# A change to a kernel

A Trainium2 kernel in raw Bass. Each change is traced through the code before it is run; then its result is given, and at the end why.

## The inputs

The reference program's inputs, by name, type and shape:

~~~text
L0_attn_x: float32 [8, 256, 128]
L0_attn_wq: float32 [128, 128]
L0_attn_wk: float32 [128, 128]
L0_attn_wv: float32 [128, 128]
L0_attn_wgq: float32 [128, 64]
L0_attn_wgk: float32 [128, 64]
L0_attn_wgv: float32 [128, 64]
L0_attn_r_out_w: float32 [64, 128]
L0_attn_gate_local_w: float32 [16, 8]
L0_attn_gate_remote_w: float32 [16, 8]
L0_attn_w_out: float32 [128, 128]
L0_ffn_Wg: float32 [128, 8]
L0_ffn_bg: float32 [8]
L0_ffn_W1: float32 [8, 128, 512]
L0_ffn_b1: float32 [8, 512]
L0_ffn_W2: float32 [8, 512, 128]
L0_ffn_b2: float32 [8, 128]
L0_c: float32 [8, 128]
L0_wmod: float32 [128, 768]
L1_attn_Wq: float32 [128, 128]
L1_attn_Wk: float32 [128, 128]
L1_attn_Wv: float32 [128, 128]
L1_attn_Wo: float32 [128, 128]
L1_ffn_w_gate: float32 [352, 128]
L1_ffn_w_up: float32 [352, 128]
L1_ffn_w_down: float32 [128, 352]
L1_c: float32 [8, 128]
L1_wmod: float32 [128, 768]
~~~

## The kernel

This version passes the check below. Parts that the changes do not touch are left out, as marked.

~~~python
from contextlib import ExitStack
import concourse.bass as bass
from concourse import mybir
ALU = mybir.AluOpType
ACT = mybir.ActivationFunctionType
BF16 = mybir.dt.bfloat16
F32 = mybir.dt.float32
I32 = mybir.dt.int32
AX = mybir.AxisListType.X
P = 128
C = 128
B = 8
T = 2
H = 16
HD = 8
# ... lines 16 to 19 left out
FH = 352
# ... lines 21 to 23 left out
K_ID = 0
K_LOC0 = K_ID + 128
K_LAT = K_LOC0 + 2 * 64
K_LOC1 = K_LAT + 2 * 64
K_Q0 = K_LOC1 + 2 * 128
K_Q1 = K_Q0 + 128
K_S = K_Q1 + 256
# ... lines 31 to 38 stand in the diff
    eng.wait_ge(sem, value)
def settle(eng):
    eng.nop(nofuse=True)
class Chain:
    def __init__(self, eng, sem, start=0):
        self.eng, self.sem, self.n, self.it, self.per = eng, sem, start, None, 0
    def __call__(self, ins):
        ins.then_inc(self.sem, 1)
        self.n += 1
        self.eng.wait_ge(self.sem, self.n if self.it is None else self.it * self.per + self.n)
# ... lines 49 to 51 left out
    def leave(self, first, trips):
        took = self.n + first * self.per - self.at
        assert took == self.per, (self.sem, took, self.per)
        self.n = self.at + trips * self.per
        self.it = None
def has(b, lo, hi):
    return not isinstance(b, int) or lo <= b < hi
# ... lines 59 to 74 left out
def setup(nc, io, m, loads):
    with ExitStack() as ctx:
        def sb(name, shape, dt=F32):
            return ctx.enter_context(nc.sbuf_tensor(name, shape, dt))
        def sem(name):
            return ctx.enter_context(nc.semaphore(name))
        c_sb = sb("c_sb", [B, 2, C])
        c_exp = sb("c_exp", [B, 2, C])
        c_sig = sb("c_sig", [B, 2, C])
        c_silu = sb("c_silu", [B, 2, C])
        cT = sb("cT", [P, 2, B])
        wmod = [sb(f"wmod{i}", [P, 6 * C]) for i in range(2)]
        mod8 = sb("mod8", [B, 2, 6 * C])
        gsgn = sb("gsgn", [B, 2, 2, C])
        gabs = sb("gabs", [B, 2, 2, C])
        wqT0 = sb("wqT0", [P, C])
        gcol = sb("gcol", [P, 2])
        G = sb("G", [P, 2, H])
# ... lines 93 to 101 stand in the diff
        @block.sync
# ... lines 103 to 145 stand in the diff
            nc.gpsimd.memset(m["hT"][:], 0.0)
            nc.gpsimd.memset(m["mhalf"][:], -0.5)
            for k in range(2):
                nc.gpsimd.memset(m["V"][k][:], 0.0)
                last = nc.gpsimd.memset(m["GV"][k][:], 0.0)
            link(last)
            link(nc.gpsimd.memset(m["ones"][:], 1.0))
            link(nc.gpsimd.memset(m["wraw1"][96:128, :, 2, :], 0.0))
            for r in range(2):
                for k in range(2):
                    nc.gpsimd.memset(m["V0"][k][64 * r:64 * r + 64, :, :, 9 * r + 8:9 * r + 9], 1.0)
                    last = nc.gpsimd.memset(m["GV"][k][64 * r:64 * r + 64, :, 9 * r + 8:9 * r + 9], 1.0)
                link(last)
        @block.vector
        def _(dve):
            link = Chain(dve, s_chain)
            dve.wait_ge(s_exp, 1)
            link(nc.vector.tensor_scalar_add(c_sig[:], c_exp[:], 1.0))
            link(nc.vector.reciprocal(c_exp[:], c_sig[:]))
# ... lines 165 to 178 stand in the diff
            link(nc.vector.tensor_scalar_add(sg, sg, -1.0))
# ... lines 180 to 199 stand in the diff
            nc.vector.tensor_copy(m["w1T"][:], ps[6][:, 128:512].rearrange("p (w f) -> p w f", w=3))
            dve.wait_ge(s_pe, 7)
            nc.vector.tensor_copy(m["b1T"][:], ps[7][:, 0:E * HC]).then_inc(s_dve, 1)
# ... lines 203 to 243 stand in the diff
    J = P // W
    KW = 2 * W
    FR = P // J
    NP = C // FR
    NU = 6 if L0 else 8
    NT = NU // T
    scale = float(HD) ** -0.5
    JOBS = ([(0, "V1", 0), (0, "T", 1), (1, "K", 1), (1, "RT", -1), (2, "Q0", 1), (2, "R", -1), (3, "Q1", 1), (3, "GA", 1),
             (4, "V0", 1), (4, "CT", -1), (5, "GB", 1), (5, "Y", -1)] if L0 else
            [(0, "T", 1), (1, "K", 1), (2, "Q0", 1), (3, "CT", -1), (4, "V0", 1), (5, "Y", -1)])
    NAMES = [name for _, name, _ in JOBS]
    GATE = (0, 2) if L0 else (6, 1)
    with ExitStack() as ctx:
        def sb(name, shape, dt=F32):
            return ctx.enter_context(nc.sbuf_tensor(f"a{layer}_{name}", shape, dt))
        def pb(name):
            return ctx.enter_context(nc.psum_tensor(f"a{layer}_{name}", [P, 512], F32))
        def sem(name):
            return ctx.enter_context(nc.semaphore(f"a{layer}_{name}"))
# ... lines 263 to 273 left out
        Osel = sb("Osel", [P, T, H, 9])
        coef = sb("coef", [P, 2, T, H])
# ... lines 276 to 278 left out
        if L0:
# ... lines 280 to 284 left out
            gz = [sb(f"gz{k}", [P, 2, T, H]) for k in range(2)]
# ... lines 286 to 290 left out
        hT, Qbd, V, GV, con, identb, modT, x = (m[k] for k in ["hT", "Qbd", "V0" if L0 else "V1", "GV", "con", "identb", "modT", "x"])
        wk, wv = (m["wk0"][:], m["wv0"][:]) if L0 else (m["w1T"][:, 0, :], m["w1T"][:, 1, :])
        wo = m["wo0"][:] if L0 else m["w1T"][:, 2, :]
        WqD = m["WqD0" if L0 else "WqD1"]
        gates_b = m["gates0"] if L0 else m["rows1"]
        ident = con[:, K_ID:K_ID + 128]
# ... lines 297 to 301 left out
        filled = {name: sem(f"{name}_filled") for name in NAMES}
        read = {name: sem(f"{name}_read") for name in NAMES}
        s_scores, s_shift, s_prob, s_tr, s_pT, s_pv, s_oev = [sem(n) for n in [
            "scores_ready", "shifted", "probs_ready", "probs_transposed", "pT_ready", "pv_done", "O_read"]]
        NOE = NU if L0 else T
        s_mv, s_rstd, s_xn, s_pool4, s_rem, s_comb, s_x, s_loc, s_h2, s_coef = [sem(n) for n in [
            "stats_ready", "rstd_ready", "xn_ready", "pooled_ready", "rem_ready", "comb_ready", "x_updated",
            "local_done", "windows_ready", "coef_ready"]]
        s_ones, s_dch, s_pch = sem("ones_set"), sem("dve_chain"), sem("pool_chain")
        block = ctx.enter_context(nc.Block())
# ... lines 312 to 316 left out
        def kind(u):
            return u % NT == 1, (u % NT) // 2
        @block.gpsimd
        def _(pool):
            link = Chain(pool, s_pch)
            link.per_pair = 2 * (2 + L0)
            def rstd_of(b):
# ... lines 324 to 329 left out
                nc.gpsimd.tensor_tensor(shift[:], rstd[:], negmean[:], ALU.mult).then_inc(s_rstd, 1)
# ... lines 331 to 348 left out
            def slot(b, k, par):
# ... lines 350 to 354 left out
                if L0 and k == 3 and has(b - 1, 0, B):
                    pool.wait_ge(s_coef, b)
                    wait(pool, s_comb, b - 1)
                    nc.gpsimd.tensor_tensor(local[:].rearrange("p t (h d) -> p (t h) d", d=HD),
                                            Osel[:, :, :, 0:8].rearrange("p t h d -> p (t h) d"),
                                            coef[:, 0].rearrange("p t h -> p (t h)").unsqueeze(2).to_broadcast([P, T * H, HD]),
                                            ALU.mult).then_inc(s_loc, 1)
# ... lines 362 to 377 left out
        def _(dve):
# ... lines 379 to 389 left out
            def spread_q(b, par, name):
                bank = bank_of[name]
# ... lines 392 to 399 left out
            def latents(b, par):
                bank = bank_of["GB"]
# ... lines 402 to 410 left out
            def softmax_shift(n, u, slot_of):
# ... lines 412 to 417 left out
                nc.vector.tensor_tensor(prob[:, slot_of, :].rearrange("p (h k) -> p h k", h=heads), s3,
                                        mx.unsqueeze(2).to_broadcast([P, heads, 512 // heads]), ALU.subtract).then_inc(s_shift, 1)
            def read_o(n, b, u):
                t = u // NT
                if not L0:
# ... lines 423 to 425 left out
                    for j in range(J):
                        o = bankO[t][W * j:W * j + W, 0:H * 18].rearrange("p (h j e) -> p h j e", j=J, e=9)[:, :, j, :]
# ... lines 428 to 430 left out
                lat, g = kind(u)
                dve.wait_ge(s_pv, n + 1)
                if lat:
# ... lines 434 to 436 left out
                    nc.vector.tensor_tensor(rem[:, t, :].rearrange("p (h d) -> p h d", d=HD), o[:, :, 0:8],
                                            recl[:].unsqueeze(2).to_broadcast([P, LATH, HD]), ALU.mult).then_inc(s_oev, 1)
# ... lines 439 to 445 left out
            def combine(b, par):
                dve.wait_ge(s_oev, NOE * (b + 1))
                if not L0:
                    link(nc.vector.reciprocal(coef[:, 0], Osel[:, :, :, 8]))
                    nc.vector.tensor_tensor(comb[:].rearrange("p t (h d) -> p (t h) d", d=HD),
                                            Osel[:, :, :, 0:8].rearrange("p t h d -> p (t h) d"),
                                            coef[:, 0].rearrange("p t h -> p (t h)").unsqueeze(2).to_broadcast([P, T * H, HD]),
                                            ALU.mult).then_inc(s_comb, 1)
# ... lines 454 to 456 left out
                nc.vector.scalar_tensor_tensor(coef[:, 0], gz[par][:, 0], 1.0, Osel[:, :, :, 8], ALU.add, ALU.mult)
                link(nc.vector.tensor_scalar_add(coef[:, 1], gz[par][:, 1], 1.0))
                nc.vector.reciprocal(coef[:], coef[:]).then_inc(s_coef, 1)
            def scale_remote(b):
                dve.wait_ge(s_coef, b + 1)
                dve.wait_ge(filled["R"], b + 1)
                wait(dve, s_comb, b)
                nc.vector.tensor_tensor(remote[:].rearrange("p t (h d) -> p t h d", d=HD),
# ... lines 465 to 470 stand in the diff
                                        gates_b[:, b, 0:C].unsqueeze(1).to_broadcast([P, T, C]), ALU.mult).then_inc(read["Y"], 1)
            def slot(b, k, par):
                if k == GATE[0] and has(b - GATE[1], 0, B):
                    gate_y(b - GATE[1])
                n, ub, u, _ = near(b, k, 0)
                if has(ub, 0, B):
                    softmax_shift(n, u, (NU * par + u) % 4)
                if k == 2 and has(b - 1, 0, B):
                    combine(b - 1, 1 - par)
                if L0 and k == 3 and has(b - 1, 0, B):
                    scale_remote(b - 1)
                n2, ub2, u2, _ = near(b, k, 2)
# ... lines 483 to 495 left out
        @block.scalar
        def _(act):
            def normalise(b):
                act.wait_ge(s_rstd, b + 1)
                wait(act, filled["T"], b)
                for t in range(T):
                    last = nc.scalar.activation(xn[:, t, :], x[:, T * b + t, :], ACT.Identity, bias=shift[:, t:t + 1],
                                                scale=rstd[:, t:t + 1])
                last.then_inc(s_xn, 1)
            def evacuate(b, par, name):
                bank = bank_of[name]
                act.wait_ge(filled[name], b + 1)
                if name == "T":
                    if L0:
                        wait(act, s_pool4, b)
                    last = nc.scalar.activation(hT[:, PAD:PAD + T * P], bank[:, 0:T * P], ACT.Identity,
                                                bias=modT[:, layer, 0, bass.ds(b, 1)], scale=modT[:, layer, 1, bass.ds(b, 1)])
                elif name == "K":
                    for s in range(4):
                        last = nc.scalar.activation(Km[par][:, :, s, :], bank[:].rearrange("p (g k) -> p g k", k=KW), ACT.Copy,
                                                    scale=con[:, K_S + s:K_S + s + 1])
                elif name[0] == "V" and L0:
                    half = int(name[1])
                    for r in range(2):
                        last = nc.scalar.copy(
                            V[par][64 * r:64 * r + 64, 4 * half:4 * half + 4, :, 9 * r:9 * r + 8],
                            bank[64 * r:64 * r + 64, :].rearrange("p (w a r d) -> p w a r d", w=4, r=2, d=HD)[:, :, :, r, :])
                elif name == "V0":
                    last = nc.scalar.copy(V[par].rearrange("p w h e -> p (w h) e")[:, :, 0:8],
                                          bank[:].rearrange("p (g d) -> p g d", d=HD))
                elif name == "GA":
                    nc.scalar.activation(GQT[par][:], bank[0:64, 0:256].rearrange("p (t q) -> p t q", t=T), ACT.Copy, scale=scale)
                    wait(act, s_coef, b - 1)
                    last = nc.scalar.activation(gz[par][:], bank[:, 256:320].rearrange("p (t a h) -> p a t h", t=T, a=2), ACT.Exp,
                                                scale=-1.0)
# ... lines 531 to 535 left out
            def slot(b, k, par):
                if k == 0 and has(b + 1, 0, B):
                    normalise(b + 1)
                n1, ub1, u1, _ = near(b, k, 1)
                if has(ub1, 0, B):
                    act.wait_ge(s_tr, n1 + 1)
                    wait(act, s_pv, n1 - 1)
                    nc.scalar.copy(pT[:, u1 % 2, :], bankT[u1 % 2][:]).then_inc(s_pT, 1)
                if has(b, 0, B):
                    n, _, u, _ = near(b, k, 0)
                    r = (NU * par + u) % 4
                    act.wait_ge(s_shift, n + 1)
                    nc.scalar.activation(prob[:, r, :], prob[:, r, :], ACT.Exp).then_inc(s_prob, 1)
# ... lines 549 to 556 left out
        def _(pe):
            def bank_free(b, i):
                if not isinstance(b, int):
                    q = (i - 2) % len(JOBS)
                    _, name, db = JOBS[q]
                    pe.wait_ge(read[name], b + db + (1 if q < i else 0))
                    return
                for q in range(i % 2, len(JOBS), 2):
                    _, name, db = JOBS[q]
                    if q != i:
                        wait(pe, read[name], max(0, min(B, b + db + (1 if q < i else 0))))
            def job(b, name):
                bank = bank_of[name]
# ... lines 570 to 596 left out
                    nc.tensor.matmul(bank[0:64, 0:NLAT], m["wgk"][:], pool4[:, 0, :], start=True, stop=True)
                    last = nc.tensor.matmul(bank[:, 64:128], pool4[:].rearrange("p a n -> p (a n)"), m["wgv"][:],
                                            start=True, stop=True)
                elif name == "GA":
                    nc.tensor.matmul(bank[0:64, 0:256], m["wgq"][:], hT[:, PAD:PAD + T * P], start=True, stop=True)
                    for t in range(T):
                        last = nc.tensor.matmul(bank[:, 256 + 32 * t:288 + 32 * t], hT[:, PAD + P * t:PAD + P * t + P], m["WG"][:],
                                                start=True, stop=True)
# ... lines 605 to 612 left out
                        last = nc.tensor.matmul(bank[:, C * t:C * t + C], remT[:, t, :], m["rout"][:], start=True, stop=True)
# ... lines 614 to 622 left out
            def scores(n, b, u, par):
# ... lines 624 to 632 left out
                bank = bankS[u % 2]
# ... lines 634 to 659 left out
            def values(n, b, u, par):
# ... lines 661 to 671 left out
                for i in range(4):
# ... lines 673 to 675 left out
                    elif L0:
# ... lines 677 to 682 left out
            def slot(b, k, par):
                todo = [(i, name, b + db) for i, (at, name, db) in enumerate(JOBS) if at == k]
# ... lines 685 to 699 left out
def build(nc, io, out):
    with ExitStack() as ctx:
        def sb(name, shape, dt=F32):
            return ctx.enter_context(nc.sbuf_tensor(name, shape, dt))
        m = {
            "con": sb("con", [P, K_END]), "identb": sb("identb", [P, P], BF16), "maskb": sb("maskb", [P, K_Q0 - K_LOC0], BF16),
            "x": sb("x", [P, B * T, C]), "modT": sb("modT", [P, 2, 6, B]),
            "gates0": sb("gates0", [P, B, 2 * C]), "rows1": sb("rows1", [P, B, 4 * C]),
            "wq0": sb("wq0", [P, C]), "wk0": sb("wk0", [P, C]), "wv0": sb("wv0", [P, C]), "wo0": sb("wo0", [P, C]),
            "wgq": sb("wgq", [P, 64]), "wgk": sb("wgk", [P, 64]), "wgv": sb("wgv", [P, 64]), "rout": sb("rout", [64, C]),
            "WG": sb("WG", [P, 32]), "WqD0": sb("WqD0", [P, 4, 4, 32]), "WqD1": sb("WqD1", [P, 2, 2, 64]),
            "w1T": sb("w1T", [P, 3, C]), "b1T": sb("b1T", [P, E * HC]),
            "w1": sb("w1", [P, E, HC * P]), "w2": sb("w2", [P, E * HC, C]), "wg": sb("wg", [P, E]), "bg": sb("bg", [1, E]),
            "b2": sb("b2", [E, C]), "wraw1": sb("wraw1", [P, 2, 3, C]), "wraw2": sb("wraw2", [P, FH]),
            "hT": sb("hT", [P, PAD + T * P + PAD]), "ones": sb("ones", [1, P]), "mhalf": sb("mhalf", [P, 2]),
            "Qbd": [sb(f"Qbd{k}", [P, 4, T, P]) for k in range(2)],
            "V": [sb(f"V{k}", [P, 8 * 8 * 18]) for k in range(2)],
            "GV": [sb(f"GV{k}", [P, 4, 18]) for k in range(2)],
# ... lines 718 to 731 stand in the diff
        def pb(name):
            return ctx.enter_context(nc.psum_tensor(f"e_{name}", [P, 512], F32))
        def sem(name):
            return ctx.enter_context(nc.semaphore(f"e_{name}"))
        stats, mv, veps, rstd = sb("stats", [P, T, 6]), sb("mv", [P, T, 2]), sb("veps", [P, T]), sb("rstd", [P, T])
# ... lines 737 to 746 left out
        bankH = [pb(f"H{c}") for c in range(HC)]
        bankY = [pb("Y0"), pb("Y1")]
        bankF = pb("F")
        x, con, modT = m["x"], m["con"], m["modT"]
        ident = con[:, K_ID:K_ID + 128]
        s_hid, s_gelu, s_y, s_acc, s_ff, s_fe, s_mv, s_rstd, s_xn, s_lg, s_ex, s_sel, s_x, s_dch, s_pch = [sem(n) for n in [
            "hidden_ready", "gelu_done", "y_ready", "accumulated", "front_filled", "front_read", "stats_ready", "rstd_ready",
            "xn_ready", "logits_ready", "exp_ready", "weights_ready", "x_updated", "dve_chain", "pool_chain"]]
        NF = 4
# ... lines 756 to 761 stand in the diff
            link.per_pair = 4
            def rstd_of(b):
                pool.wait_ge(s_mv, b + 1)
                settle(pool)
                link(nc.gpsimd.tensor_scalar_add(veps[:], mv[:, :, 1], 1e-5))
                nc.gpsimd.tensor_tensor(rstd[:], veps[:], m["mhalf"][:, 0:T], ALU.pow).then_inc(s_rstd, 1)
            def update(b, par):
                pool.wait_ge(s_acc, E * (b + 1))
                wait(pool, s_x, b)
                link(nc.gpsimd.tensor_tensor(yg[:], acc[par][:], m["gates0"][:, b, C:2 * C].unsqueeze(1).to_broadcast([P, T, C]),
                                             ALU.mult))
                xt = x[:, bass.ds(T * b, T), :]
                nc.gpsimd.tensor_tensor(xt, xt, yg[:], ALU.add).then_inc(s_x, 1)
            def slot(b, k, par):
                if k == 0 and has(b, 1, B + 1):
                    update(b - 1, 1 - par)
# ... lines 778 to 783 stand in the diff
        @block.vector
        def _(dve):
            link = Chain(dve, s_dch)
            link.per_pair = 2 * 13
# ... lines 788 to 796 left out
            def normalise(b):
                dve.wait_ge(s_rstd, b + 1)
                wait(dve, s_ff, NF * (b - 1) + 1)
                for t in range(T):
                    last = nc.vector.tensor_scalar(xn[:, t, :], x[:, T * b + t, :], mv[:, t, 0:1], rstd[:, t:t + 1],
                                                   ALU.subtract, ALU.mult)
                last.then_inc(s_xn, 1)
            def logits(b):
                dve.wait_ge(s_ff, NF * b + job["G"] + 1)
                l3 = bankF[:, 0:T * E].rearrange("p (t e) -> p t e", t=T)
                link(nc.vector.tensor_reduce(top[:], l3, AX, ALU.max))
                nc.vector.tensor_tensor(lg[:], l3, top[:].unsqueeze(2).to_broadcast([P, T, E]), ALU.subtract).then_inc(s_fe, 1)
            def select(b, par):
# ... lines 810 to 812 left out
                link(nc.vector.tensor_tensor(prb[:], ex[:], tot[:].unsqueeze(2).to_broadcast([P, T, E]), ALU.mult))
                other = prb[:].unsqueeze(2).to_broadcast([P, T, E, E])
                own = prb[:].unsqueeze(3).to_broadcast([P, T, E, E])
# ... lines 816 to 819 left out
                link(nc.vector.tensor_tensor(eq2, eq2, con[:, K_TRI:K_TRI + E * E].unsqueeze(1).to_broadcast(flat), ALU.mult))
                link(nc.vector.tensor_tensor(gt2, gt2, eq2, ALU.add))
                link(nc.vector.tensor_reduce(rank[:], gt[:], AX, ALU.add))
                link(nc.vector.scalar_tensor_tensor(prb[:], rank[:], 1.5, prb[:], ALU.is_lt, ALU.mult))
# ... lines 824 to 826 left out
                nc.vector.tensor_tensor(sel[par][:], prb[:], tot[:].unsqueeze(2).to_broadcast([P, T, E]), ALU.mult).then_inc(s_sel, 1)
# ... lines 828 to 858 left out
        def _(act):
            def feed_h(b, par):
                act.wait_ge(s_ff, NF * b + 1)
                nc.scalar.activation(hTe[par][:], bankF[:, 0:T * P], ACT.Identity,
                                     bias=modT[:, 0, 3, bass.ds(b, 1)], scale=modT[:, 0, 4, bass.ds(b, 1)]).then_inc(s_fe, 1)
            def gelu(n, e, par):
                wait(act, s_y, n - 1)
                for c in range(HC):
                    act.wait_ge(s_hid, HC * n + c + 1)
                    nc.scalar.activation(hid[e % 2][:, c, :], bankH[c][:, 0:T * P], ACT.Gelu_apprx_tanh,
                                         bias=m["b1T"][:, HC * e + c:HC * e + c + 1]).then_inc(s_gelu, 1)
            def fronts_of(b, k, par):
                if k == 1:
                    feed_h(b, par)
                if k == 3:
                    act.wait_ge(s_fe, NF * b + job["G"] + 1)
                    wait(act, s_sel, b)
                    nc.scalar.activation(ex[:], lg[:], ACT.Exp).then_inc(s_ex, 1)
                if k == 5:
                    act.wait_ge(s_ff, NF * b + job["ST"] + 1)
                    nc.scalar.copy(selT[:], bankF[0:E, 0:T * P]).then_inc(s_fe, 1)
                if k == 6:
                    act.wait_ge(s_ff, NF * b + job["B2"] + 1)
                    wait(act, s_acc, E * (b - 1) + 1)
                    nc.scalar.copy(b2s[:], bankF[:, 0:T * C].rearrange("p (t c) -> p t c", t=T)).then_inc(s_fe, 1)
            def slot(b, k, par):
                e, nb = (k + 1) % E, b + (k + 1) // E
                if has(nb, 0, B):
                    gelu(E * b + k + 1, e, par)
                if has(b, 0, B - 1):
                    fronts_of(b + 1, k, 1 - par)
            def prologue():
                for k in (1, 3, 5, 6):
                    fronts_of(0, k, 0)
                gelu(0, 0, 0)
            run(act, E, slot, prologue, ahead=0, after=1)
        @block.tensor
        def _(pe):
# ... lines 897 to 942 left out
            def prologue():
                pe.wait_ge(loads["ffn"], 16 * 5)
# ... lines 945 to 951 left out
class Chain2:
    def __init__(self, eng, sem, per_pair):
        self.eng, self.sem, self.n, self.it, self.per, self.per_pair = eng, sem, 0, None, 0, per_pair
    def mark(self, ins):
        ins.then_inc(self.sem, 1)
        self.n += 1
    def meet(self):
        self.eng.wait_ge(self.sem, self.n if self.it is None else self.it * self.per + self.n)
    enter, leave = Chain.enter, Chain.leave
class Quantiser:
    STEPS = 7
    def __init__(self, nc, ctx, name, n):
        def sb(s, shape):
            return ctx.enter_context(nc.sbuf_tensor(f"{name}_{s}", shape, F32))
# ... lines 966 to 968 left out
        self.scaled, self.rounded, self.done, self.chain = (ctx.enter_context(nc.semaphore(f"{name}_{s}"))
                                                            for s in ("scaled", "rounded", "quantised", "chain"))
    def step(self, k, i, chain, src3):
# ... lines 972 to 982 left out
        elif k == 3:
            v.scalar_tensor_tensor(self.v[:].rearrange("p (g k) -> p g k", k=16), src3, TIE,
                                   self.rs[:].unsqueeze(2).to_broadcast(blocks), ALU.mult, ALU.mult).then_inc(self.scaled, 1)
# ... lines 986 to 994 left out
    def rescale(self, eng, v, i, out):
        eng.wait_ge(self.rounded, i + 1)
        v.tensor_tensor(out.rearrange("p (g k) -> p g k", k=16), self.grid[:].rearrange("p (g k) -> p g k", k=16),
                        self.sc[:].unsqueeze(2).to_broadcast([P, self.n // 16, 16]), ALU.mult).then_inc(self.done, 1)
def quant_ffn(nc, m, loads, out):
    with ExitStack() as ctx:
        def sb(name, shape, dt=F32):
            return ctx.enter_context(nc.sbuf_tensor(f"q_{name}", shape, dt))
        def sem(name):
            return ctx.enter_context(nc.semaphore(f"q_{name}"))
# ... lines 1005 to 1022 left out
        x, con, rows = m["x"], m["con"], m["rows1"]
        ident = con[:, K_ID:K_ID + 128]
        (s_wT, s_wTe, s_xT, s_xTe, s_gu, s_sg, s_u, s_uT, s_uTe, s_y, s_yg, s_x, s_mv, s_rstd, s_xn, s_h, s_out, s_dch,
         s_pch) = [sem(n) for n in ["w_transposed", "w_ready", "x_transposed", "xT_ready", "gate_up_ready", "silu_ready", "u_ready",
                                    "u_transposed", "uT_ready", "y_ready", "yg_ready", "x_updated", "stats_ready", "rstd_ready",
                                    "xn_ready", "h_ready", "stored", "dve_chain", "pool_chain"]]
        block = ctx.enter_context(nc.Block())
        @block.sync
        def _(sp):
            for b in range(B):
                sp.wait_ge(s_x, b + 2)
                sp.dma_start(out[b].rearrange("(t p) f -> p t f", p=P), x[:, T * b:T * b + T, :]).then_inc(s_out, 16)
            sp.wait_ge(s_out, 16 * B)
        @block.gpsimd
        def _(pool):
            link = Chain(pool, s_pch)
            link.per_pair = 2 * 3
            def rstd_of(b):
                pool.wait_ge(s_mv, b + 1)
                wait(pool, s_xn, b)
                settle(pool)
                nc.gpsimd.tensor_scalar_mul(negmean[:], mv[:, :, 0], -1.0)
                link(nc.gpsimd.tensor_scalar_add(veps[:], mv[:, :, 1], 1e-5))
                link(nc.gpsimd.tensor_tensor(rstd[:], veps[:], m["mhalf"][:, 0:T], ALU.pow))
                nc.gpsimd.tensor_tensor(shift[:], rstd[:], negmean[:], ALU.mult).then_inc(s_rstd, 1)
            def modulate(b):
                pool.wait_ge(s_xn, b + 1)
                link(nc.gpsimd.tensor_tensor(xm[:], xn[:], rows[:, b, 2 * C:3 * C].unsqueeze(1).to_broadcast([P, T, C]), ALU.mult))
                wait(pool, qx.scaled, b)
                nc.gpsimd.tensor_tensor(h[:], xm[:], rows[:, b, C:2 * C].unsqueeze(1).to_broadcast([P, T, C]), ALU.add)\
                    .then_inc(s_h, 1)
            def slot(after, k, par):
                b = after - 1
                if has(b, 0, B - 3):
                    rstd_of(b + 3)
                    modulate(b + 3)
                if has(b, 0, B):
                    wait(pool, s_uT, b)
                    qu.rescale(pool, nc.gpsimd, b, uq[:])
                if has(b, 1, B + 1):
                    pool.wait_ge(s_yg, b)
                    xt = x[:, bass.ds(T * (b - 1), T), :]
                    nc.gpsimd.tensor_tensor(xt, xt, yg[:], ALU.add).then_inc(s_x, 1)
            def prologue():
                nc.gpsimd.memset(yg[:], 0.0).then_inc(s_x, 1)
                for b in range(3):
                    rstd_of(b)
                    modulate(b)
            run(pool, 1, slot, prologue, [link], -1, 2)
        @block.vector
        def _(dve):
# ... lines 1074 to 1118 left out
            def prologue():
                stats_of(0)
                dve.wait_ge(loads["q"], 16 * 5)
# ... lines 1122 to 1133 left out
        def _(act):
            def normalise(b):
                act.wait_ge(s_rstd, b + 1)
                wait(act, s_h, b)
                for t in range(T):
                    last = nc.scalar.activation(xn[:, t, :], x[:, T * b + t, :], ACT.Identity, bias=shift[:, t:t + 1],
                                                scale=rstd[:, t:t + 1])
                last.then_inc(s_xn, 1)
            def move_x(b):
                act.wait_ge(s_xT, b + 1)
                nc.scalar.copy(hqT[:], bankX[:, 0:T * P].rearrange("p (t q) -> p t q", t=T)).then_inc(s_xTe, 1)
            def silu(b):
                act.wait_ge(s_gu, b + 1)
                nc.scalar.activation(sg[:], guv[:, :, 0, 0:FH], ACT.Silu).then_inc(s_sg, 1)
            def slot(after, k, par):
                b = after - 1
                if has(b, 0, B - 1):
                    move_x(b + 1)
                if has(b, 0, B - 3):
                    normalise(b + 3)
                if has(b, 0, B - 1):
                    silu(b + 1)
                if has(b, 0, B):
                    act.wait_ge(s_uT, b + 1)
                    nc.scalar.copy(uT[:, 0:2], bankU[0][:].rearrange("p (c t q) -> p c t q", c=2, t=T))
                    nc.scalar.copy(uT[0:96, 2], bankU[1][0:96, 0:T * P].rearrange("p (t q) -> p t q", t=T)).then_inc(s_uTe, 1)
            def prologue():
                for b in range(2):
                    normalise(b)
                act.wait_ge(s_wT, 1)
                for a in range(2):
                    nc.scalar.copy(wguT[:, a, :], bankU[a][:, 0:3 * P])
                nc.scalar.copy(wdT[:, 0:2, :], bankX[:, 0:2 * P].rearrange("p (c q) -> p c q", c=2))
                nc.scalar.copy(wdT[0:96, 2, :], bankX[0:96, 2 * P:3 * P]).then_inc(s_wTe, 1)
                move_x(0)
                normalise(2)
                silu(0)
            run(act, 1, slot, prologue, ahead=-1, after=2)
        @block.tensor
        def _(pe):
            def gate_up(b):
                pe.wait_ge(qx.done, b + 1)
                for t in range(T):
                    last = nc.tensor.transpose(bankX[:, P * t:P * t + P], hq[:, C * t:C * t + C], ident)
                last.then_inc(s_xT, 1)
                pe.wait_ge(s_xTe, b + 1)
                wait(pe, s_u, b)
                for t in range(T):
                    for a in range(2):
                        last = nc.tensor.matmul(guv[:, t, a, 0:FH], hqT[:, t, :], wguT[:, a, 0:FH], start=True, stop=True)
                last.then_inc(s_gu, 1)
            def down(b):
                pe.wait_ge(qu.done, b + 1)
                for c, (at, w) in enumerate(FCH):
                    for t in range(T):
                        out = bankU[c // 2][0:w, 256 * (c % 2) + P * t:256 * (c % 2) + P * t + P]
                        last = nc.tensor.transpose(out, uq[:, FH * t + at:FH * t + at + w], ident)
                last.then_inc(s_uT, 1)
                pe.wait_ge(s_uTe, b + 1)
                wait(pe, s_yg, b)
                for t in range(T):
                    for c, (at, w) in enumerate(FCH):
                        last = nc.tensor.matmul(bankY[:, C * t:C * t + C], uT[0:w, c, t, :], wdT[0:w, c, :], start=c == 0, stop=c == 2)
                last.then_inc(s_y, 1)
            def slot(after, k, par):
                b = after - 1
                if has(b, 0, B - 1):
                    gate_up(b + 1)
                if has(b, 0, B):
                    down(b)
            def prologue():
                pe.wait_ge(qw1.done, 1)
                pe.wait_ge(qw2.done, 1)
                for a in range(2):
                    for c in range(3):
                        nc.tensor.transpose(bankU[a][:, P * c:P * c + P], wq[:, 3 * C * a + C * c:3 * C * a + C * c + C], ident)
                for c, (at, w) in enumerate(FCH):
                    last = nc.tensor.transpose(bankX[0:w, P * c:P * c + P], wdq[:, at:at + w], ident)
                last.then_inc(s_wT, 1)
                pe.wait_ge(s_wTe, 1)
                gate_up(0)
            run(pe, 1, slot, prologue, ahead=-1, after=2)
def constants(np):
    k = np.zeros((P, K_END), np.float32)
# ... lines 1218 to 1226 left out
    for t in range(T):
        k[:, K_LOC0 + 64 * t:K_LOC0 + 64 * t + 64] = window(32, t)
# ... lines 1229 to 1231 left out
    s = np.float32(HD) ** -0.5
    k[:, K_Q0:K_Q0 + 128] = (row // 32 == q // 32) * s
    for g in range(2):
        k[:, K_Q1 + 128 * g:K_Q1 + 128 * g + 128] = ((row // 64 == q // 64) & (row % 64 // 32 == g)) * s
    k[:, K_S:K_S + 4] = row % 32 // 8 == np.arange(4)[None, :]
# ... lines 1237 to 1244 stand in the diff
        "L0_ffn_W2", "L0_ffn_b2", "L0_c", "L0_wmod", "L1_attn_Wq", "L1_attn_Wk", "L1_attn_Wv", "L1_attn_Wo", "L1_ffn_w_gate",
        "L1_ffn_w_up", "L1_ffn_w_down", "L1_c", "L1_wmod"]
def kernel(**inputs):
    import numpy as np
    import concourse.bacc as bacc
    from concourse.bass_utils import run_bass_kernel_spmd
    nc = bacc.Bacc("TRN2", target_bir_lowering=False, num_devices=1)
    arrays, io = {}, {}
    for name in _INS:
        a = np.ascontiguousarray(inputs[name])
        arrays[f"in_{name}"] = a
        io[name] = nc.dram_tensor(f"in_{name}", a.shape, mybir.dt.from_np(a.dtype), kind="ExternalInput").ap()
    arrays["constants"] = constants(np)
    io["constants"] = nc.dram_tensor("constants", (P, K_END), F32, kind="ExternalInput").ap()
    out = nc.dram_tensor("out", (B, T * P, C), F32, kind="ExternalOutput").ap()
    build(nc, io, out)
    r = run_bass_kernel_spmd(nc, [arrays], core_ids=[0])
    return r.results[0]["out"]
~~~

## The check

Each version is built for the chip and then run in the instruction-level simulator with its race detector on. The run must end, and the outputs must be finite and agree with the reference within bounds. A version can fail by a data race, a semaphore race, a deadlock, NaN or inf, wrong values, a read of memory that it has not written, or a refusal by the build. The simulator fills memory that was never written with NaN and refuses most reads of bytes that still belong to an earlier tile.

## Change 1, to the kernel above

~~~diff
--- before.py
+++ after.py
@@ -31,8 +31,8 @@
 K_GK = K_S + 4
 K_H = K_GK + 8
 K_TRI = K_H + 16
-K_SEL = K_TRI + 64
-K_END = K_SEL + 8 * 128
+K_END = K_TRI + 64
+MODT = [(0, 0), (0, 1), (0, 3), (0, 4), (1, 0), (1, 1)]
 def wait(eng, sem, value):
     if isinstance(value, int) and value <= 0:
         return
@@ -93,9 +93,9 @@
         wraw = sb("wraw", [P, 4, C])
         b1row = sb("b1row", [E * HC, C])
         ps = [ctx.enter_context(nc.psum_tensor(f"su{i}", [P, 512], F32)) for i in range(8)]
-        s_small, s_c, s_wm, s_w0, s_exp, s_pe, s_dve, s_act, s_chain, s_ev, s_pool = [
-            sem(n) for n in ["ld_const", "ld_c", "ld_wmod", "ld_w", "c_exp_done", "pe_filled", "dve_done",
-                             "act_done", "dve_chain", "bank_empty", "pool_done"]]
+        s_con, s_c, s_wm, s_wq, s_w0, s_w1, s_exp, s_pe, s_dve, s_chain, s_pool, s_mod = [
+            sem(n) for n in ["ld_const", "ld_c", "ld_wmod", "ld_wq0", "ld_w0", "ld_w1", "c_exp_done", "pe_filled", "dve_done",
+                             "dve_chain", "pool_done", "mod_stored"]]
         con = m["con"]
         ident = con[:, K_ID:K_ID + 128]
         block = ctx.enter_context(nc.Block())
@@ -103,43 +103,43 @@
         def _(sp):
             sp.dma_start(c_sb[:, 0, :], io["L0_c"]).then_inc(s_c, 16)
             sp.dma_start(c_sb[:, 1, :], io["L1_c"]).then_inc(s_c, 16)
-            sp.dma_start(con[:], io["constants"]).then_inc(s_small, 16)
+            sp.dma_start(con[:], io["constants"]).then_inc(s_con, 16)
             sp.dma_start(wmod[0][:], io["L0_wmod"]).then_inc(s_wm, 16)
+            sp.dma_start(wmod[1][:], io["L1_wmod"]).then_inc(s_wm, 16)
             sp.dma_start(m["x"][:], io["L0_attn_x"].rearrange("b (t p) f -> p (b t) f", p=P)).then_inc(loads["x"], 16)
-            sp.dma_start(m["wq0"][:], io["L0_attn_wq"]).then_inc(s_w0, 16)
-            sp.dma_start(gcol[:, 0:1], io["L0_attn_gate_local_w"].rearrange("h (d a) -> (h d) a", a=1)).then_inc(s_w0, 16)
-            sp.dma_start(gcol[:, 1:2], io["L0_attn_gate_remote_w"].rearrange("h (d a) -> (h d) a", a=1)).then_inc(s_w0, 16)
             sp.dma_start(m["wk0"][:], io["L0_attn_wk"]).then_inc(s_w0, 16)
             sp.dma_start(m["wv0"][:], io["L0_attn_wv"]).then_inc(s_w0, 16)
-            sp.dma_start(m["wgq"][:], io["L0_attn_wgq"]).then_inc(s_w0, 16)
-            sp.dma_start(m["wgk"][:], io["L0_attn_wgk"]).then_inc(s_w0, 16)
-            sp.dma_start(m["wgv"][:], io["L0_attn_wgv"]).then_inc(s_w0, 16)
-            sp.dma_start(m["rout"][:], io["L0_attn_r_out_w"]).then_inc(s_w0, 16)
-            sp.dma_start(m["wo0"][:], io["L0_attn_w_out"]).then_inc(s_w0, 16)
-            sp.dma_start(b1row[:], io["L0_ffn_b1"].rearrange("e (c p) -> (e c) p", p=P)).then_inc(s_w0, 16)
-            sp.wait_ge(s_w0, 16 * 15)
+            for i, n in enumerate(["Wq", "Wk", "Wv", "Wo"]):
+                sp.dma_start(wraw[:, i, :], io["L1_attn_" + n]).then_inc(s_w1, 16)
+            sp.dma_start(b1row[:], io["L0_ffn_b1"].rearrange("e (c p) -> (e c) p", p=P)).then_inc(s_w1, 16)
+            sp.wait_ge(s_dve, 4)
+            sp.dma_start(m["mod_dram"], mod8[:]).then_inc(s_mod, 16)
+            sp.wait_ge(s_mod, 16)
+            rows = m["mod_dram"].rearrange("b l (a j c) -> b l a j c", a=2, j=3)
+            for a in range(2):
+                sp.dma_start(m["gates0"][:, :, C * a:C * a + C], rows[:, 0, a, 2, :].unsqueeze(0).to_broadcast([P, B, C]))\
+                    .then_inc(loads["rows"], 16)
+            sp.dma_start(m["rows1"][:], m["mod_dram"][:, 1, 2 * C:6 * C].unsqueeze(0).to_broadcast([P, B, 4 * C]))\
+                .then_inc(loads["rows"], 16)
             sp.wait_ge(loads["x"], 16)
         @block.scalar
         def _(act):
-            act.dma_start(wmod[1][:], io["L1_wmod"]).then_inc(s_wm, 16)
-            for i, n in enumerate(["Wq", "Wk", "Wv", "Wo"]):
-                act.dma_start(wraw[:, i, :], io["L1_attn_" + n]).then_inc(s_w0, 16)
+            act.dma_start(m["wq0"][:], io["L0_attn_wq"]).then_inc(s_wq, 16)
+            act.dma_start(gcol[:, 0:1], io["L0_attn_gate_local_w"].rearrange("h (d a) -> (h d) a", a=1)).then_inc(s_wq, 16)
+            act.dma_start(gcol[:, 1:2], io["L0_attn_gate_remote_w"].rearrange("h (d a) -> (h d) a", a=1)).then_inc(s_wq, 16)
+            act.wait_ge(s_c, 32)
+            nc.scalar.activation(c_exp[:], c_sb[:], ACT.Exp, scale=-1.0).then_inc(s_exp, 1)
+            act.dma_start(m["wgq"][:], io["L0_attn_wgq"]).then_inc(s_w0, 16)
+            act.dma_start(m["wgk"][:], io["L0_attn_wgk"]).then_inc(s_w0, 16)
+            act.dma_start(m["wgv"][:], io["L0_attn_wgv"]).then_inc(s_w0, 16)
+            act.dma_start(m["rout"][:], io["L0_attn_r_out_w"]).then_inc(s_w0, 16)
+            act.dma_start(m["wo0"][:], io["L0_attn_w_out"]).then_inc(s_w0, 16)
             act.dma_start(m["w1"][:], io["L0_ffn_W1"].rearrange("e f n -> f e n")).then_inc(loads["ffn"], 16)
             act.dma_start(m["w2"][:], io["L0_ffn_W2"].rearrange("e (c p) f -> p (e c) f", p=P)).then_inc(loads["ffn"], 16)
             act.dma_start(m["wg"][:], io["L0_ffn_Wg"]).then_inc(loads["ffn"], 16)
             act.dma_start(m["bg"][:], io["L0_ffn_bg"].rearrange("(a e) -> a e", a=1)).then_inc(loads["ffn"], 16)
             act.dma_start(m["b2"][:], io["L0_ffn_b2"]).then_inc(loads["ffn"], 16)
-            for i, n in enumerate(["w_gate", "w_up"]):
-                act.dma_start(m["wraw1"][:, i, 0:2, :], io["L1_ffn_" + n][0:256, :].rearrange("(k p) f -> p k f", p=P)).then_inc(loads["q"], 16)
-                act.dma_start(m["wraw1"][0:96, i, 2, :], io["L1_ffn_" + n][256:FH, :]).then_inc(loads["q"], 16)
-            act.dma_start(m["wraw2"][:], io["L1_ffn_w_down"]).then_inc(loads["q"], 16)
-            act.wait_ge(s_c, 32)
-            nc.scalar.activation(c_exp[:], c_sb[:], ACT.Exp, scale=-1.0).then_inc(s_exp, 1)
-            for b in range(B):
-                act.wait_ge(s_pe, 8 + 2 * b)
-                nc.scalar.copy(m["gates0"][:, b, :], ps[2 * (b % 2)][:, 0:256]).then_inc(s_act, 1)
-                act.wait_ge(s_pe, 9 + 2 * b)
-                nc.scalar.copy(m["rows1"][:, b, :], ps[2 * (b % 2) + 1][:, :]).then_inc(s_act, 1)
+            act.wait_ge(s_w0, 16 * 7)
         @block.gpsimd
         def _(pool):
             link = Chain(pool, s_pool)
@@ -165,14 +165,20 @@
             nc.vector.tensor_tensor(c_silu[:], c_sb[:], c_exp[:], ALU.mult).then_inc(s_dve, 1)
             dve.wait_ge(s_pe, 1)
             nc.vector.tensor_copy(cT[:], ps[4][:, 0:2 * B].rearrange("p (l b) -> p l b", l=2)).then_inc(s_dve, 1)
+            dve.wait_ge(s_wq, 16 * 3)
+            dve.wait_ge(s_con, 16)
+            for i in range(2):
+                nc.vector.tensor_scalar(G[:, i, :], con[:, K_H:K_H + H], gcol[:, i:i + 1], None, ALU.mult)
             dve.wait_ge(s_pe, 2)
-            for i in range(2):
-                link(nc.vector.tensor_copy(m["modT"][:, i], ps[5][:, 48 * i:48 * i + 48].rearrange("p (j b) -> p j b", b=B)))
-                link(nc.vector.tensor_scalar_add(m["modT"][:, i, 1:5:3, :], m["modT"][:, i, 1:5:3, :], 1.0))
+            nc.vector.tensor_copy(wqT0[:], ps[7][:, 0:128]).then_inc(s_dve, 1)
+            nc.vector.tensor_copy(m["identb"][:], ident)
+            nc.vector.tensor_copy(m["maskb"][:], con[:, K_LOC0:K_Q0])
+            for j in range(4):
+                nc.vector.tensor_copy(m["WqD0"][:, :, j, :], m["wq0"][:].rearrange("p (g f) -> p g f", g=4))
             dve.wait_ge(s_pe, 3)
             for i in range(2):
                 for j in range(2):
-                    link(nc.vector.tensor_copy(mod8[:, i, 384 * j:384 * j + 384], ps[6 if j == 0 else 7][0:B, :384] if i == 0 else ps[2 * j][0:B, :384]))
+                    link(nc.vector.tensor_copy(mod8[:, i, 384 * j:384 * j + 384], ps[2 * i + j][0:B, :384]))
             gate = mod8[:].rearrange("p l (a j c) -> p (l a) j c", a=2, j=3)[:, :, 2, :]
             sg, ab = (t[:].rearrange("p l a c -> p (l a) c") for t in (gsgn, gabs))
             link(nc.vector.tensor_scalar(sg, gate, 0.0, 2.0, ALU.is_ge, ALU.mult))
@@ -180,20 +186,12 @@
             link(nc.vector.tensor_tensor(ab, gate, sg, ALU.mult))
             link(nc.vector.scalar_tensor_tensor(gate, ab, 0.25, sg, ALU.max, ALU.mult))
             nc.vector.tensor_scalar_add(mod8[:, 1, 4 * C:5 * C], mod8[:, 1, 4 * C:5 * C], 1.0).then_inc(s_dve, 1)
-            dve.wait_ge(s_small, 16)
-            nc.vector.tensor_copy(m["identb"][:], ident)
-            nc.vector.tensor_copy(m["maskb"][:], con[:, K_LOC0:K_Q0])
-            dve.wait_ge(s_w0, 16 * 15)
             dve.wait_ge(s_pe, 4)
-            nc.vector.tensor_copy(wqT0[:], ps[4][:, 0:128])
-            for i in range(2):
-                last = nc.vector.tensor_scalar(G[:, i, :], con[:, K_H:K_H + H], gcol[:, i:i + 1], None, ALU.mult)
-            last.then_inc(s_dve, 1)
-            for p in range(4):
-                for j in range(4):
-                    nc.vector.tensor_copy(m["WqD0"][:, p, j, :], m["wq0"][:, 32 * p:32 * p + 32])
+            for i, j in MODT:
+                last = nc.vector.tensor_scalar_add(m["modT"][:, i, j, :], ps[5][:, 48 * i + B * j:48 * i + B * j + B],
+                                                   1.0 if j % 3 == 1 else 0.0)
             dve.wait_ge(s_pe, 5)
-            nc.vector.tensor_copy(m["WG"][:], ps[5][:, 0:32])
+            nc.vector.tensor_copy(m["WG"][:], ps[4][:, 0:32])
             dve.wait_ge(s_pe, 6)
             for j in range(2):
                 nc.vector.tensor_copy(m["WqD1"][:, :, j, :], ps[6][:, 0:128].rearrange("p (g f) -> p g f", g=2))
@@ -203,41 +201,31 @@
             dve.wait_ge(s_dve, 5)
         @block.tensor
         def _(pe):
-            pe.wait_ge(s_small, 16)
+            pe.wait_ge(s_con, 16)
             pe.wait_ge(s_dve, 1)
             for i in range(2):
                 last = nc.tensor.transpose(ps[4][:, B * i:B * i + B], c_silu[:, i, :], con[0:B, 0:B])
             last.then_inc(s_pe, 1)
+            pe.wait_ge(s_wq, 16 * 3)
+            nc.tensor.transpose(ps[7][:, 0:128], m["wq0"][:], ident).then_inc(s_pe, 1)
             pe.wait_ge(s_dve, 2)
             pe.wait_ge(s_wm, 32)
             for i in range(2):
-                for j in range(6):
-                    last = nc.tensor.matmul(ps[5][:, 48 * i + B * j:48 * i + B * j + B], wmod[i][:, C * j:C * j + C], cT[:, i, :],
+                for j in range(2):
+                    last = nc.tensor.matmul(ps[2 * i + j][0:B, 0:384], cT[:, i, :], wmod[i][:, 384 * j:384 * j + 384],
                                             start=True, stop=True)
             last.then_inc(s_pe, 1)
-            for i in range(2):
-                for j in range(2):
-                    bank = ps[6 + j] if i == 0 else ps[2 * j]
-                    last = nc.tensor.matmul(bank[0:B, 0:384], cT[:, i, :], wmod[i][:, 384 * j:384 * j + 384], start=True, stop=True)
+            for i, j in MODT:
+                last = nc.tensor.matmul(ps[5][:, 48 * i + B * j:48 * i + B * j + B], wmod[i][:, C * j:C * j + C], cT[:, i, :],
+                                        start=True, stop=True)
             last.then_inc(s_pe, 1)
-            pe.wait_ge(s_w0, 16 * 15)
-            nc.tensor.transpose(ps[4][:, 0:128], m["wq0"][:], ident).then_inc(s_pe, 1)
-            pe.wait_ge(s_dve, 4)
-            nc.tensor.matmul(ps[5][:, 0:32], wqT0[:], G[:].rearrange("p a h -> p (a h)"), start=True, stop=True).then_inc(s_pe, 1)
+            pe.wait_ge(s_dve, 3)
+            nc.tensor.matmul(ps[4][:, 0:32], wqT0[:], G[:].rearrange("p a h -> p (a h)"), start=True, stop=True).then_inc(s_pe, 1)
+            pe.wait_ge(s_w1, 16 * 5)
             for i in range(4):
                 last = nc.tensor.transpose(ps[6][:, 128 * i:128 * i + 128], wraw[:, i, :], ident)
             last.then_inc(s_pe, 1)
             nc.tensor.transpose(ps[7][:, 0:E * HC], b1row[:], con[0:E * HC, 0:E * HC]).then_inc(s_pe, 1)
-            for b in range(B):
-                pick = con[0:B, K_SEL + 128 * b:K_SEL + 128 * b + 128]
-                if b >= 2:
-                    pe.wait_ge(s_act, 2 * (b - 1))
-                for j in range(2):
-                    last = nc.tensor.matmul(ps[2 * (b % 2)][:, 128 * j:128 * j + 128], pick, mod8[:, 0, 384 * j + 256:384 * j + 384],
-                                            start=True, stop=True)
-                last.then_inc(s_pe, 1)
-                nc.tensor.matmul(ps[2 * (b % 2) + 1][:, :], pick, mod8[:, 1, 256:768], start=True, stop=True).then_inc(s_pe, 1)
-            pe.wait_ge(s_act, 2 * B)
 def attention(nc, m, layer):
     L0 = layer == 0
     W = 32 if L0 else 64
@@ -465,6 +453,8 @@
                                         bank_of["R"][:, 0:256].rearrange("p (t h d) -> p t h d", t=T, d=HD),
                                         coef[:, 1].unsqueeze(3).to_broadcast([P, T, H, HD]), ALU.mult).then_inc(read["R"], 1)
             def gate_y(b):
+                if L0 and isinstance(b, int) and b == 0:
+                    dve.wait_ge(m["ld_rows"], 16 * 3)
                 dve.wait_ge(filled["Y"], b + 1)
                 wait(dve, s_x, b)
                 nc.vector.tensor_tensor(yg[:], bank_of["Y"][:, 0:256].rearrange("p (t c) -> p t c", t=T),
@@ -718,14 +708,16 @@
         }
         m["V0"] = [v[:].rearrange("p (w a e) -> p w a e", w=8, e=18) for v in m["V"]]
         m["V1"] = [v[:, 0:4 * H * 9].rearrange("p (w h e) -> p w h e", w=4, e=9) for v in m["V"]]
-        loads = {k: ctx.enter_context(nc.semaphore(f"ld_{k}")) for k in ["x", "ffn", "q"]}
+        loads = {k: ctx.enter_context(nc.semaphore(f"ld_{k}")) for k in ["x", "ffn", "q", "rows"]}
+        m["ld_rows"] = loads["rows"]
+        m["mod_dram"] = nc.dram_tensor("modulation", (B, 2, 6 * C), F32, kind="Internal").ap()
         m["ld_x"] = loads["x"]
         setup(nc, io, m, loads)
         attention(nc, m, 0)
-        experts(nc, m, loads)
+        experts(nc, io, m, loads)
         attention(nc, m, 1)
         quant_ffn(nc, m, loads, out)
-def experts(nc, m, loads):
+def experts(nc, io, m, loads):
     with ExitStack() as ctx:
         def sb(name, shape, dt=F32):
             return ctx.enter_context(nc.sbuf_tensor(f"e_{name}", shape, dt))
@@ -756,6 +748,12 @@
         fronts = [(1, "T"), (2, "G"), (5, "ST"), (6, "B2")]
         job = {name: i for i, (_, name) in enumerate(fronts)}
         block = ctx.enter_context(nc.Block())
+        @block.sync
+        def _(sp):
+            for i, n in enumerate(["w_gate", "w_up"]):
+                sp.dma_start(m["wraw1"][:, i, 0:2, :], io["L1_ffn_" + n][0:256, :].rearrange("(k p) f -> p k f", p=P)).then_inc(loads["q"], 16)
+                sp.dma_start(m["wraw1"][0:96, i, 2, :], io["L1_ffn_" + n][256:FH, :]).then_inc(loads["q"], 16)
+            sp.dma_start(m["wraw2"][:], io["L1_ffn_w_down"]).then_inc(loads["q"], 16)
         @block.gpsimd
         def _(pool):
             link = Chain(pool, s_pch)
@@ -778,6 +776,7 @@
                 if k == 7 and has(b, -1, B - 2):
                     rstd_of(b + 2)
             def prologue():
+                pool.wait_ge(m["ld_rows"], 16 * 3)
                 rstd_of(0)
                 rstd_of(1)
             run(pool, E, slot, prologue, [link], 0, 1)
@@ -1237,8 +1236,6 @@
     k[:, K_GK:K_GK + 8] = (row // 8 == np.arange(8)[None, :]) * 0.25
     k[:, K_H:K_H + 16] = row // 8 == np.arange(16)[None, :]
     k[:, K_TRI:K_TRI + 64] = (np.arange(8)[None, :] < np.arange(8)[:, None]).reshape(1, 64)
-    for b in range(B):
-        k[b, K_SEL + 128 * b:K_SEL + 128 * b + 128] = 1.0
     return k
 _INS = ["L0_attn_x", "L0_attn_wq", "L0_attn_wk", "L0_attn_wv", "L0_attn_wgq", "L0_attn_wgk", "L0_attn_wgv", "L0_attn_r_out_w",
         "L0_attn_gate_local_w", "L0_attn_gate_remote_w", "L0_attn_w_out", "L0_ffn_Wg", "L0_ffn_bg", "L0_ffn_W1", "L0_ffn_b1",
~~~

### Trace

1. Hunks in order.
- Constants: `K_SEL` goes, `K_END = K_TRI + 64`, and the `MODT` list of six pairs arrives.
- Setup semaphores: `s_small`, `s_act` and `s_ev` go; `s_con`, `s_wq`, `s_w1` and `s_mod` arrive.
- SP: loads are regrouped, `mod8` goes to `mod_dram`, and three broadcast DMAs fill `gates0` and `rows1` on `loads["rows"]`.
- ACT: `wq0`/`gcol` loads come first, the PSUM copies of gates are gone, and there is a wait on `s_w0`.
- DVE: `G`, `wqT0`, `identb` and `WqD0` move earlier; `mod8` comes from `ps[0..3]`, `modT` from `ps[5]`, `WG` from `ps[4]`.
- PE: the same reorder; the pick matmuls are gone.
- `gate_y`: a conditional wait on `ld_rows`.
- `build`: `mod_dram`, `ld_rows`, and `io` passed to `experts`.
- `experts`: an SP block loads `wraw1`/`wraw2`; the Pool prologue waits on `ld_rows`.
- `constants`: the pick rows are removed.

2. Do the load counts meet their waits? `s_c` gets 32, `s_con` 16, `s_wm` 32 (both on SP). `s_wq` gets 3 x 16 = 48, and DVE and PE both wait for 48. `s_w0` gets wk0 and wv0 on SP plus wgq, wgk, wgv, rout and wo0 on ACT: seven, closed by `act.wait_ge(s_w0, 16 * 7)`. `s_w1` gets four `wraw` and one `b1row`: five, and PE waits for 80. Each wait is the full total, which is the only value at which the Trainium skill's DMA page says that all data has landed.

3. Can PE and DVE deadlock? `s_pe` becomes 1 (cT), 2 (wq0 transpose), 3 (mod8), 4 (MODT), 5 (WG), 6 (wraw), 7 (b1row). `s_dve` becomes 1 (silu), 2 (cT), 3 (wqT0), 4 (mod8), 5 (b1T). PE needs 1 before the first, 2 before the third and 3 before the fifth. DVE needs pe 1 for its 2, pe 2 for its 3 and pe 3 for its 4. No cycle exists, and SP's wait for 4 is met.

4. Are the PSUM banks reused safely? `ps[4]` is rewritten by WG after DVE read cT; PE has waited for `s_dve` 3, past the 2 of that read. `ps[7]` is rewritten by b1row after the `wqT0` copy, which is the increment to 3. `ps[0..3]`, `ps[5]` and `ps[6]` each have a single use. The six MODT groups in `ps[5]` are complete single matmuls with `start=True`, so clearing bits costs no partial sum. DVE reads them only after pe 4.

5. Is PE's read of `G` ordered, when only the `wqT0` copy increments? The two `G` writes precede that copy on DVE, a strict FIFO, and the `wqT0` increment to 3 follows them. `G` reads `con` and `gcol` after both full waits. That order stands.

6. Does `modT` lose a column that is read? Printed readers use `[layer, 0]`, `[layer, 1]` and `[0, 3]`, `[0, 4]`. `MODT` holds (0,0), (0,1), (0,3), (0,4), (1,0), (1,1). The added 1.0 falls where `j % 3 == 1`, that is j = 1 and 4, as the old `1:5:3` did. The values match. `WqD0` gets [P, 4, 32] from `wq0` split by g, the same bytes as the old loop over p.

7. Is the DRAM round trip right? SP waits for `s_dve` 4, stores `mod8` [8, 2, 768], waits for `s_mod` 16, then reads. Thus the DRAM write is complete before the reads. `rows[:, 0, a, 2, :]` is [8, 128] at 384a + 256, the old slices; it goes to `gates0[:, :, 128a:128a+128]`. `rows1` takes 256:768 of layer 1, as before. `mod8` may be freed after `s_mod`. The destinations live in `build`.

8. `loads["q"]` now comes from `experts`: five DMAs, and `quant_ffn` waits `dve.wait_ge(loads["q"], 16 * 5)`. The memset of `wraw1[96:128, :, 2, :]` and the DMA to `0:96` are disjoint. The removed pick matmuls took their `s_act` waits with them, and no printed line still names `K_SEL`, `s_act` or `s_small`.

9. Who orders the three row DMAs with their readers? At setup's end SP waits only for `loads["x"]`; nothing waits for `loads["rows"]` there. Before, ACT wrote these rows and PE waited for all copies. The Pool reads `gates0` in `update` after `pool.wait_ge(m["ld_rows"], 16 * 3)`, and layer 1 and `quant_ffn` come after that. The remaining reader is layer 0's `gate_y`, on DVE.

10. Does `if L0 and isinstance(b, int) and b == 0` fire before the first `gate_y`? For L0, `GATE = (0, 2)`, so `gate_y(0)` is called from slot b = 2, k = 0. The slots run partly with integer b and partly inside a loop with a symbolic b, as `has` and the symbolic branch of `bank_free` show. Inside the loop every `has` is true, so the loop may hold only b with `b - 2 >= 0` and `b + 1 < 8`: it may begin at 2, not before.

11. `Chain.leave(first, trips)` scales `first` by a pair's count. `experts` uses `has(b, -1, B - 2)`, which allows symbolic b up to 5, and the quantiser's `has(b, 0, B - 3)` with b = after - 1 gives the same 5. Guards this exact fit pairs (2, 3) and (4, 5). `run` itself is among the left-out lines, so the first symbolic b is not shown.

12. If the loop starts at 2, then `gate_y(b - 2)` gets a symbolic value on its first call, the integer test is false, and the wait is never emitted. DVE would read `gates0[:, b, 0:C]` with `filled["Y"]` and `s_x` as its only waits, neither of which follows from the DMA. If slots up to 2 are unrolled, b = 0 is an integer, and the 48 is awaited once before every later read on DVE.

13. Weighing: setup's counts, banks and values close. The one open place is the layer 0 read of `gates0`. The guards favour a loop that starts at slot 2, which leaves DMA write and DVE read unordered; the line's own form suggests that its writer expected an integer. The forecast is a data race on `gates0`, with a pass nearly as likely.

Verdict before the run: it fails with a data race (chance of passing: 50 in 100).

### Result

The version failed with a data race.

~~~text
RaceCondition: Single-core race (core 0)
READ(gates0) without proper synchronization with prior op WRITE(gates0) that updates ld_rows to 16, but this READ only waited on ld_rows >= 0. The prior op is SDMA packets on HWDGE queue of SP (qSPDynamicHW) engines 0,1,2,3,4,5,6,7,8,9,10,11,12,13,14,15 (#14 on engine 0).
Prior Instruction I-68 :  SP DMACopy wait:S[mod_stored]>=16 out=[dt.float32@gates0_set:[[2048, 128], [256, 8], [1, 128]]] in=[dt.float32@modulation_set+256:[[0, 128], [1536, 8], [1, 128]]] queue=qSPDynamicHW mode=Copy oob_is_err=True cce_op=AluOpType.bypass single_packet=False ant_dge_precooked=True  update:S[ld_rows]+=16
Current Instruction I-617 : DVE TensorTensor out=[dt.float32@a0_yg_set:[[256, 128], [1, 256]]] in=[dt.float32@a0_J1_set:[[512, 128], [1, 256]], dt.float32@gates0_set:R[DVE_tmp_622][[2048, 128], [0, 2], [1, 128]]] op=AluOpType.mult  update:S[a0_Y_read]++1
~~~

## Trying a fix

Step 12 found it. The DVE read I-617 indexes `gates0` through register `DVE_tmp_622`, so `b` is symbolic. The integer test drops the wait: `ld_rows >= 0` stands against I-68's update to 16. `gate_y` must await all 48 for symbolic `b` too, while earlier work still overlaps the loads.

~~~diff
--- before.py
+++ after.py
@@ -454,5 +454,5 @@
                                         coef[:, 1].unsqueeze(3).to_broadcast([P, T, H, HD]), ALU.mult).then_inc(read["R"], 1)
             def gate_y(b):
-                if L0 and isinstance(b, int) and b == 0:
+                if L0:
                     dve.wait_ge(m["ld_rows"], 16 * 3)
                 dve.wait_ge(filled["Y"], b + 1)
~~~

Every layer 0 `gate_y` now waits for `ld_rows` 48, the full total of three DMAs, before reading `gates0`. Nothing lowers that count in the printed code, so repeating the wait in the loop is harmless, and SP's transfers depend on nothing in attention, so no cycle arises. The Pool already waits for 48 in `experts`, before `rows1` is used. The remaining risk is a later fault, perhaps in the moved `wraw1` loads, that this race hid. Chance of passing: 88 in 100.

The patched version passed the check.

The pass confirms that the dropped wait was the fault, and it showed no later one, so the feared trouble with the `wraw1` loads did not appear; the patched version was not run on a chip. The patch cures the race: the first `gate_y` needs all 48, and later waits are already met. It keeps the overlap and gives up only the once-only form. A wait at the head of the DVE body would also order the read, but would hold back earlier work.

## Why change 1 failed

The rule comes from the Trainium skill's DMA page: only the full count on the completion semaphore says that the data has landed, and the reader has to come after a wait for it, its own or one that it is ordered behind. Before the change ACT wrote `gates0` inside setup, and PE's `pe.wait_ge(s_act, 2 * B)` held that block open until the copies were done. A chip has the same missing order; whether the stale read would occur there depends on timing and was not run.

The trace in hindsight. The forecast was right. Steps 10 and 12 decided it. Step 11 rested on a guess about the left-out `run`, inferred from the guards; the register in the message's operand settles that the read was emitted with a symbolic batch. Step 13 left a pass "nearly as likely", a doubt the message closes. The trace named no second fault, and the run of the patched version showed none.

To carry over. When a one-time wait is guarded by `isinstance(b, int)` in a body that also runs with a loop register, find the slot that makes the first guarded call and check that its index is still a Python integer there.
